# A change to a kernel

A Trainium2 kernel in raw Bass. Each change is traced through the code before it is run; then its result is given, and at the end why.

## The inputs

From the reference program:

~~~python
kernel_name = 'mk_xattn_ffn_d1_seqx_r2_2a8f8b'
~~~

The reference program's inputs, by name, type and shape:

~~~text
x: float32 [32, 256, 512]
ctx_1024: float32 [32, 256, 512]
mask_SxS2_bk0: bool [256, 256]
L0_xattn_wq: float32 [512, 512]
L0_xattn_bq: float32 [512]
L0_xattn_wk: float32 [512, 512]
L0_xattn_bk: float32 [512]
L0_xattn_wv: float32 [512, 512]
L0_xattn_bv: float32 [512]
L0_xattn_wo: float32 [512, 512]
L0_xattn_bo: float32 [512]
L0_ffn_w_gate: float32 [512, 8]
L0_ffn_c_fc: float32 [8, 512, 1536]
L0_ffn_c_proj: float32 [8, 768, 512]
~~~

## The kernel

This version passes the check below. Parts that the changes do not touch are left out, as marked.

~~~python
import concourse.bass as bass
from concourse import mybir
F32 = mybir.dt.float32
F32R = mybir.dt.float32r
BF16 = mybir.dt.bfloat16
I32 = mybir.dt.int32
U32 = mybir.dt.uint32
U8 = mybir.dt.uint8
ALU = mybir.AluOpType
ACT = mybir.ActivationFunctionType
X_AXIS = mybir.AxisListType.X
P = 128
BATCH, SEQ, D = 32, 256, 512
HEADS, DK = 16, 32
TILES = SEQ // P
DC = D // P
HPC = P // DK
TOKENS = BATCH * SEQ
EXPERTS, TOP_K, CAPACITY = 8, 2, 2048
DFF = 3 * D
GATE = DFF // 2
MC = GATE // P
SLOTS = CAPACITY // P
CHUNK = 512
CT = CHUNK // P
CHUNKS = CAPACITY // CHUNK
PIECE = 2
PIECES = MC // PIECE
LN_EPS = 1e-5
MASKED = 1e9
OVER = float(1 << 20)
SCALE = float(DK) ** -0.5
LAG = 3
PASSES = ((0, 0), (0, 1), (1, 0))
HALVES = 2
STACKED = 16 * len(PASSES) * HPC
W_ORDER = (1, 0, 2, 3)
def need(eng, sem, value):
    if isinstance(value, int) and value <= 0:
        return
    eng.wait_ge(sem, value)
def is_step(n, number):
    return isinstance(n, int) and n == number
def settle(eng):
    eng.nop(nofuse=True)
def attention_block(nc, x, ctx_t, mask, w_attn, b_qk, b_v, b_o, w_gate, out, xn2_rows, table):
    from contextlib import ExitStack
    x_rows = x.rearrange("(b t p) d -> b p t d", t=TILES, p=P)
    out_rows = out[0:TOKENS, :].rearrange("(b t p) d -> b p t d", t=TILES, p=P)
    xn2_out = xn2_rows[0:TOKENS, :].rearrange("(b t p) d -> b p t d", t=TILES, p=P)
    with ExitStack() as stack:
        def sb(name, shape, dt=F32):
            return stack.enter_context(nc.sbuf_tensor(name, shape, dt))
        def ps(name, shape):
            return stack.enter_context(nc.psum_tensor(name, shape, F32))
        def sem(name):
            return stack.enter_context(nc.semaphore(name))
        w_hi = sb("w_hi", [P, 4, DC, D], F32R)
        w_lo = sb("w_lo", [P, 4, DC, D], F32R)
        w_parts = (w_hi, w_lo)
        wg = sb("wg", [P, DC, EXPERTS])
        bias_qk = sb("bias_qk", [P, 2, DC])
        bias_v = sb("bias_v", [P, D])
        bias_o = sb("bias_o", [P, D])
        mask_u8 = sb("mask_u8", [P, TILES, SEQ], U8)
        mask_add = sb("mask_add", [P, TILES, SEQ])
        row_any = sb("row_any", [P, TILES])
        ident = sb("ident", [P, P])
        before = sb("before", [P, P], BF16)
        ones = sb("ones", [P, P], BF16)
        expert_ids = sb("expert_ids", [P, EXPERTS])
        list_base = sb("list_base", [P, TILES, EXPERTS])
        half_pow = sb("half_pow", [P, TILES])
        tok_ids = sb("tok_ids", [P, TILES])
        default_rec = sb("default_rec", [P, SLOTS, 2], I32)
        xin = sb("xin", [P, 2, TILES, D])
        xn = sb("xn", [P, TILES, D])
        xt = [sb("xt_hi", [P, DC, SEQ], F32R), sb("xt_lo", [P, DC, SEQ], F32R)]
        x_bo = sb("x_bo", [P, TILES, D])
        zeros = x_bo[:, 0, :]
        cin = sb("cin", [P, DC, SEQ])
        ct = [sb("ct_hi", [P, 2, DC, SEQ], F32R), sb("ct_lo", [P, 2, DC, SEQ], F32R)]
        qk = [sb("qk_hi", [P, 2, DC, SEQ], F32R), sb("qk_lo", [P, 2, DC, SEQ], F32R)]
        stacks = [sb(f"{name}_stack", [len(PASSES) * DK, DC, HPC, SEQ], F32R) for name in "qk"]
        v = sb("v", [P, 2, TILES, D])
        scores_sb = sb("scores_sb", [P, 4, TILES, SEQ])
        neg_scores = scores_sb[:, 0:2]
        probs_t = scores_sb[:, 2:4]
        probs = sb("probs", [P, 4, TILES, SEQ])
        low = sb("low", [P, 4, TILES])
        row_sum = sb("row_sum", [P, 4, TILES])
        row_inv = sb("row_inv", [P, 4, TILES])
        at = [sb("at_hi", [P, DC, SEQ], F32R), sb("at_lo", [P, DC, SEQ], F32R)]
        x2_xn2 = sb("x2_xn2", [P, 2, TILES, D])
        x2, xn2 = x2_xn2[:, 0], x2_xn2[:, 1]
        x2t = x2.rearrange("p t (c i) -> p (t c) i", i=SEQ)
        w_raw = [a.rearrange("p a t (c i) -> p (a t c) i", i=i).rearrange("p (c j) i -> p c (j i)", j=D // i)
                 for a, i in ((x2_xn2, D), (probs, SEQ), (v, D), (scores_sb, SEQ))]
        stats = sb("stats", [P, 2, TILES, 6])
        moments = sb("moments", [P, 2, TILES, 2])
        shifted = sb("shifted", [P, 2, TILES])
        rstd = sb("rstd", [P, 2, TILES])
        logits = sb("logits", [P, TILES, EXPERTS])
        top = sb("top", [P, TILES, 8])
        top_at = sb("top_at", [P, TILES, 8], U32)
        top_id = sb("top_id", [P, TILES, TOP_K])
        chosen = sb("chosen", [P, TILES, TOP_K, EXPERTS])
        member = sb("member", [P, TILES, EXPERTS], BF16)
        members_before = sb("members_before", [P, EXPERTS], BF16)
        fall = sb("fall", [P, TILES, 8])
        weight_exp = sb("weight_exp", [P, TILES, 8])
        weight_sum = sb("weight_sum", [P, TILES])
        weight_inv = sb("weight_inv", [P, TILES])
        over = sb("over", [P, TILES, EXPERTS])
        place = sb("place", [P, TILES, EXPERTS])
        place_k = sb("place_k", [P, TILES, TOP_K, EXPERTS])
        place_f = sb("place_f", [P, TILES, TOP_K])
        place_i = sb("place_i", [P, TILES, TOP_K], I32)
        rec = sb("rec", [P, TILES, TOP_K, 2], I32)
        scores_ps = [ps(f"scores_ps{i}", [P, TILES, SEQ]) for i in range(2)]
        probs_t_ps = [ps(f"probs_t_ps{i}", [P, TILES, SEQ]) for i in range(2)]
        attn_ps = [ps(f"attn_ps{i}", [P, 512]) for i in range(2)]
        bank_a = ps("bank_a", [P, 512])
        bank_b = ps("bank_b", [P, 512])
        setup_loaded = sem("setup_loaded")
# ... lines 126 to 153 left out
        masked = sem("masked")
        exped = sem("exped")
        inverted = sem("inverted")
        normed = sem("normed")
        turned = sem("turned")
        turned_copied = sem("turned_copied")
        attended = sem("attended")
        at_hi_done = sem("at_hi_done")
        at_split = sem("at_split")
        wo_full = sem("wo_full")
        x2_ready = sem("x2_ready")
# ... lines 165 to 184 left out
        def steps(eng, step):
            for n in range(-2, LOOPED):
                step(n, n % 2)
            with eng.Fori(LOOPED // 2, (BATCH - 3) // 2) as j:
                step(j * 2 + 1, 1, inner=True)
                step(j * 2 + 2, 0, inner=True)
            for n in range(BATCH - 3, BATCH + 1):
                step(n, n % 2)
        X, Y = 0, 1
        QK_AT = {1: (1, 0, Y), 2: (1, 1, X), 7: (0, 0, X), 9: (0, 1, Y)}
        WEIGHTS_AT = {5: 2, 6: 3}
        LOOPED = 3
        def bank_of(role, p):
            return (bank_a, bank_b)[(role + p) % 2]
        def has(n, inner, ahead):
            return inner or 0 <= n + ahead < BATCH
        def load_c(eng, n):
            need(eng, ct_split, n * DC)
            settle(eng)
            eng.dma_start(cin[:, :, :], ctx_t[n]).then_inc(c_loaded, 16)
        def load_x(eng, n, p):
            need(eng, xn_ready, n - 1)
            need(eng, xbo_ready, (n - 1) * TILES)
            settle(eng)
            eng.dma_start(xin[:, p, :, :], x_rows[n]).then_inc(x_loaded[p], 16)
        with nc.Block() as block:
            @block.sync
            def _(sp):
                def load_w(i):
                    sp.dma_start(w_raw[i], w_attn[W_ORDER[i]]).then_inc(w_loaded[i], 16)
                def stack_heads(which, n, half):
                    chunks = slice(half * DC // HALVES, (half + 1) * DC // HALVES)
                    need(sp, scored, (n - 1) * HEADS + (half + 1) * HEADS // HALVES)
                    settle(sp)
                    sp.wait_ge((q_ready, k_ready)[which], n * DC + (half + 1) * DC // HALVES)
                    for r in range(HPC):
                        for i, parts in enumerate(PASSES):
                            source = qk[parts[which]][r * DK:(r + 1) * DK, which, chunks, :]
                            sp.dma_start(stacks[which][i * DK:(i + 1) * DK, chunks, r, :].bitcast(F32),
                                         source.bitcast(F32)).then_inc(stacked[which][half], 16)
                def step(n, p, inner=False):
                    if is_step(n, -2):
# ... lines 227 to 241 left out
                        sp.dma_start(xn2_rows[TOKENS:TOKENS + P, :], zeros).then_inc(defaults_stored, 16)
                        return
                    if has(n, inner, 0):
                        stack_heads(1, n, 1)
# ... lines 246 to 254 left out
            def _(pool):
# ... lines 256 to 274 left out
                def records(count, i):
                    t, k = divmod(i, TOP_K)
                    pool.wait_ge(rec_ready, count)
                    settle(pool)
                    nc.gpsimd.indirect_dma_start(
                        out=table[:, :],
                        out_offset=bass.IndirectOffsetOnAxis(ap=place_i[:, t, k:k + 1].bitcast(U32), axis=0),
                        in_=rec[:, t, k, :], in_offset=None, bounds_check=EXPERTS * CAPACITY - 1,
                        oob_is_err=False).then_inc(rec_stored, 16)
                def root(which, count, var_done, shift_done, rstd_done):
                    pool.wait_ge(var_done, count)
                    settle(pool)
                    nc.gpsimd.tensor_scalar(shifted[:, which, :], moments[:, which, :, 1], LN_EPS, 0.0,
                                            ALU.add, ALU.add).then_inc(shift_done, 1)
                    pool.wait_ge(shift_done, count)
                    nc.gpsimd.tensor_tensor(rstd[:, which, :], shifted[:, which, :], half_pow[:, :],
                                            ALU.pow).then_inc(rstd_done, 1)
                def step(n, p, inner=False):
                    q = 1 - p
                    for s in range(HEADS):
                        g = n * HEADS + s
                        if (s == 0 and has(n, inner, -1)) or (s > 0 and has(n, inner, 0)):
                            r = (s - 1) % 4
                            pool.wait_ge(inverted, g)
                            settle(pool)
                            for t in range(TILES):
                                last = nc.gpsimd.tensor_scalar(probs[:, r, t, :], probs[:, r, t, :],
                                                               row_inv[:, r, t:t + 1], 1.0, ALU.mult, ALU.mult)
                            last.then_inc(normed, 1)
# ... lines 304 to 318 left out
                        if s in (6, 8) and has(n, inner, 0):
# ... lines 320 to 326 left out
                            nc.gpsimd.tensor_tensor(x_bo[:, t, :], xin[:, p, t, :], bias_o[:, :],
                                                    ALU.add).then_inc(xbo_ready, 1)
                        if s == (8 if is_step(n, -2) else 13) and has(n, inner, 2):
                            root(0, n + 3, ln1_var, ln1_shift, ln1_rstd)
                        if s < TILES * TOP_K and has(n, inner, -2):
# ... lines 332 to 335 left out
                for i in range(TILES * TOP_K):
                    records(BATCH, i)
                pool.wait_ge(rec_stored, 16 * TILES * TOP_K * BATCH)
            @block.scalar
            def _(act):
                def step(n, p, inner=False):
                    q = 1 - p
                    heads = has(n, inner, 0)
                    proj = has(n, inner, 1)
                    tail = has(n, inner, -1)
                    def weights_hi(i):
                        m = W_ORDER[i]
                        act.wait_ge(w_loaded[i], 16)
                        nc.scalar.activation(w_hi[:, m, :, :], w_raw[i], ACT.Copy,
                                             scale=1.0 if m else -SCALE).then_inc(w_hi_done, 1)
                    if is_step(n, -2):
                        weights_hi(0)
                        weights_hi(1)
                    def attn_hi(group, slot):
                        act.wait_ge(attended, group * HPC + HPC)
                        if slot == 0:
                            need(act, wo_full, n * TILES)
                        nc.scalar.copy(at[0][:, slot, :], attn_ps[slot % 2][:, 0:SEQ]).then_inc(at_hi_done, 1)
                    for s in range(HEADS):
                        g = n * HEADS + s
                        if tail if s < LAG else heads:
                            act.wait_ge(turned, g - LAG + 1)
                            need(act, attended, g - LAG - 1)
                            r = (s - LAG) % 2
                            nc.scalar.copy(probs_t[:, r], probs_t_ps[r][:, :, :]).then_inc(turned_copied, 1)
                        if s == 14 and tail:
                            act.wait_ge(fall_ready, n)
                            nc.scalar.activation(weight_exp[:, :, :], fall[:, :, :], ACT.Exp).then_inc(weight_exped, 1)
                        if heads:
                            act.wait_ge(masked, g + 1)
                            need(act, turned, g - 3)
                            for t in range(TILES):
                                last = nc.scalar.activation(probs[:, s % 4, t, :], neg_scores[:, s % 2, t, :],
                                                            ACT.Exp, scale=-1.0, bias=low[:, s % 4, t:t + 1],
                                                            accum_out=row_sum[:, s % 4, t:t + 1])
                            last.then_inc(exped, 1)
                        if s in (0, 3) and proj:
                            t = s // 3
                            if t == 0:
                                need(act, q_full, (n + 1) * 2)
                            act.wait_ge(xt_full, (n + 1) * TILES + t + 1)
                            nc.scalar.copy(xt[0][:, :, t * P:(t + 1) * P], bank_of((X, Y)[t], p)[:, :].rearrange(
                                "p (c i) -> p c i", c=DC)).then_inc(xt_hi_done, 1)
                        if s in QK_AT and proj:
                            which, half, role = QK_AT[s]
                            act.wait_ge((q_full, k_full)[which], (n + 1) * 2 + half + 1)
                            need(act, stacked[which][half], (n + 1) * STACKED)
                            if is_step(n, -1):
                                act.wait_ge(dve_const, 4)
                                act.wait_ge(setup_loaded, 80)
                            for i in range(2):
                                m = half * 2 + i
                                nc.scalar.activation(qk[0][:, which, m, :],
                                                     bank_of(role, p)[:, i * SEQ:(i + 1) * SEQ], ACT.Identity,
                                                     bias=bias_qk[:, which, m:m + 1]).then_inc(qk_hi_done[which], 1)
                        if is_step(n, -1) and s in WEIGHTS_AT:
                            weights_hi(WEIGHTS_AT[s])
                        if s == LAG and tail:
                            attn_hi(n * DC - 1, DC - 1)
                        if s > LAG and (s - LAG) % HPC == 0 and heads:
                            attn_hi(n * DC + (s - LAG) // HPC - 1, (s - LAG) // HPC - 1)
                        if s in (9, 11) and tail:
                            t = (s - 9) // 2
                            act.wait_ge(x2_stored, n * 16)
                            act.wait_ge(x2t_full, n * TILES - TILES + t + 1)
                            nc.scalar.copy(x2t[:, :, t * P:(t + 1) * P], bank_of(X, p)[:, :].rearrange(
                                "p (c i) -> p c i", c=DC)).then_inc(x2t_ready, 1)
                        if s == 14 and has(n, inner, 3):
                            load_c(act, n + 3)
                        if s == 6 and tail:
                            act.wait_ge(x2_ready, n * TILES)
                            settle(act)
                            act.dma_start(out_rows[n - 1], x2).then_inc(x2_stored, 16)
                        if s == 12 and tail:
                            act.wait_ge(xn2_ready, n)
                            settle(act)
# ... lines 417 to 421 left out
            def _(dve):
                nc.vector.memset(ones[:, :], 1.0).then_inc(dve_const, 1)
                nc.vector.memset(members_before[:, :], 0.0).then_inc(dve_const, 1)
                ROUTE = 16
                LN = 4
                def moments_of(which, chain, base, source, var_done):
                    for t in range(TILES):
                        nc.vector.bn_stats(stats[:, which, t, :], source[:, t, :]).then_inc(chain, 1)
                    dve.wait_ge(chain, base + TILES)
                    settle(dve)
                    for t in range(TILES):
                        last = nc.vector.bn_aggr(moments[:, which, t, :], stats[:, which, t, :])
                    last.then_inc(var_done, 1)
                def normalise(which, source, dst, done):
                    for t in range(TILES):
                        last = nc.vector.tensor_scalar(dst[:, t, :], source[:, t, :], moments[:, which, t, 0:1],
                                                       rstd[:, which, t:t + 1], ALU.subtract, ALU.mult)
                    last.then_inc(done, 1)
                def step(n, p, inner=False):
                    q = 1 - p
                    heads = has(n, inner, 0)
                    proj = has(n, inner, 1)
                    tail = has(n, inner, -1)
                    def split_w(i):
                        m = W_ORDER[i]
                        dve.wait_ge(w_hi_done, i + 1)
                        nc.vector.scalar_tensor_tensor(w_lo[:, m, :, :], w_raw[i], 1.0 if m else -SCALE,
                                                       w_hi[:, m, :, :].bitcast(F32), ALU.mult,
                                                       ALU.subtract).then_inc(w_split, 1)
                    def v_out(t):
                        dve.wait_ge(v_full, (n + 1) * TILES + t + 1)
                        if t == 0:
                            need(dve, attended, n * HEADS)
                        nc.vector.tensor_tensor(v[:, q, t, :], bank_of(Y, p)[:, :], bias_v[:, :],
                                                ALU.add).then_inc(v_ready, 1)
                    def attn_lo(group, slot):
                        dve.wait_ge(at_hi_done, group + 1)
                        nc.vector.tensor_tensor(at[1][:, slot, :], attn_ps[slot % 2][:, 0:SEQ],
                                                at[0][:, slot, :].bitcast(F32), ALU.subtract).then_inc(at_split, 1)
                    for s in range(HEADS):
                        g = n * HEADS + s
                        if heads:
                            dve.wait_ge(scored, g + 1)
                            need(dve, exped, g - 1)
                            settle(dve)
                            for t in range(TILES):
                                last = nc.vector.tensor_tensor_reduce(
                                    out=neg_scores[:, s % 2, t, :], in0=scores_ps[s % 2][:, t, :],
                                    in1=mask_add[:, t, :], scale=row_any[:, t:t + 1], scalar=3e38,
                                    op0=ALU.add, op1=ALU.min, accum_out=low[:, s % 4, t:t + 1])
                            last.then_inc(masked, 1)
                        if (s == 0 and tail) or (s > 0 and heads):
                            r = (s - 1) % 4
                            dve.wait_ge(exped, g)
                            need(dve, normed, g - 4)
                            nc.vector.reciprocal(row_inv[:, r, :], row_sum[:, r, :]).then_inc(inverted, 1)
                        if s in (1, 4) and proj:
                            t = s // 3
                            dve.wait_ge(xt_hi_done, (n + 1) * TILES + t + 1)
                            nc.vector.tensor_tensor(xt[1][:, :, t * P:(t + 1) * P],
                                                    bank_of((X, Y)[t], p)[:, :].rearrange("p (c i) -> p c i", c=DC),
                                                    xt[0][:, :, t * P:(t + 1) * P].bitcast(F32),
                                                    ALU.subtract).then_inc(xt_split, 1)
                        if s - 1 in QK_AT and proj:
                            which, half, role = QK_AT[s - 1]
                            dve.wait_ge(qk_hi_done[which], (n + 1) * DC + half * 2 + 2)
                            for i in range(2):
                                m = half * 2 + i
                                nc.vector.scalar_tensor_tensor(
                                    qk[1][:, which, m, :], bank_of(role, p)[:, i * SEQ:(i + 1) * SEQ],
                                    bias_qk[:, which, m:m + 1], qk[0][:, which, m, :].bitcast(F32), ALU.add,
                                    ALU.subtract).then_inc((q_ready, k_ready)[which], 1)
                        if s == 0 and tail:
                            attn_lo(n * DC - 2, DC - 2)
                        if is_step(n, -1) and s in WEIGHTS_AT:
                            split_w(WEIGHTS_AT[s])
                        if s == LAG and tail:
                            attn_lo(n * DC - 1, DC - 1)
                        if s > LAG + 1 and (s - LAG) % HPC == 1 and heads:
                            attn_lo(n * DC + (s - LAG) // HPC - 1, (s - LAG) // HPC - 1)
                        if s in (4, 5) and tail:
                            t = s - 4
                            dve.wait_ge(wo_full, n * TILES - TILES + t + 1)
# ... lines 505 to 507 left out
                            nc.vector.tensor_tensor(x2[:, t, :], bank_of((X, Y)[t], p)[:, :], x_bo[:, t, :],
                                                    ALU.add).then_inc(x2_ready, 1)
                        if s == 6 and tail:
                            dve.wait_ge(x2_ready, n * TILES)
                            settle(dve)
                            need(dve, xn2_ready, n - 1)
                            moments_of(1, ln2_step, (n - 1) * TILES, x2, ln2_var)
                        if s == 8 and tail:
                            dve.wait_ge(ln2_rstd, n)
                            need(dve, xn2_stored, (n - 1) * 16)
# ... lines 518 to 521 left out
                        if s == 12 and has(n, inner, 2):
# ... lines 523 to 525 left out
                            moments_of(0, ln1_step, (n + 2) * TILES, xin[:, p], ln1_var)
                        if s == 13 and tail:
                            base = (n - 1) * ROUTE
                            dve.wait_ge(logits_full, n)
# ... lines 530 to 556 left out
                            nc.vector.tensor_tensor(member[:, :, :], chosen[:, :, 0, :], chosen[:, :, 1, :],
                                                    ALU.add).then_inc(member_ready, 1)
                        if s == 14 and tail:
                            base = (n - 1) * ROUTE + 7
                            dve.wait_ge(weight_exped, n)
# ... lines 562 to 571 left out
                            dve.wait_ge(route_step, base + 4)
                            nc.vector.tensor_scalar(tok_ids[:, :], tok_ids[:, :], float(SEQ), None,
                                                    ALU.add).then_inc(route_step, 1)
                        if s == 14 and has(n, inner, 2):
# ... lines 576 to 578 left out
                        if s == 15 and proj:
                            v_out(1)
                        if s == 15 and tail:
                            base = (n - 1) * ROUTE + 12
                            dve.wait_ge(place_full, n)
# ... lines 584 to 620 left out
                steps(dve, step)
            @block.tensor
            def _(pe):
                pe.wait_ge(pool_const, 11)
                def transposed(bank, source, t, done):
                    for c in range(DC):
                        last = nc.tensor.transpose(bank[:, c * P:(c + 1) * P], source[:, t, c * P:(c + 1) * P],
                                                   ident[:, :])
                    last.then_inc(done, 1)
                def columns(bank, i, m, matrix, rhs):
                    first = True
                    for c in range(DC):
                        for a, b in PASSES:
                            last = nc.tensor.matmul(bank[:, i * SEQ:(i + 1) * SEQ],
                                                    w_parts[a][:, matrix, c, m * P:(m + 1) * P], rhs[b][:, c, :],
                                                    start=first, stop=(c == DC - 1 and (a, b) == PASSES[-1]))
                            first = False
                    return last
                def rows(bank, matrix, lhs, t, done, chunks=range(DC), split=None, base=0):
                    first = chunks[0] == 0
                    for c in chunks:
                        if split is not None:
                            pe.wait_ge(split, base + c + 1)
                        for a, b in PASSES:
                            last = nc.tensor.matmul(bank[:, :], lhs[a][:, c, t * P:(t + 1) * P],
                                                    w_parts[b][:, matrix, c, :],
                                                    start=first, stop=(c == DC - 1 and (a, b) == PASSES[-1]))
                            first = False
                    if chunks[-1] == DC - 1:
                        last.then_inc(done, 1)
                def step(n, p, inner=False):
                    q = 1 - p
                    heads = has(n, inner, 0)
                    proj = has(n, inner, 1)
                    tail = has(n, inner, -1)
                    xt_rhs = [part[:, :, :] for part in xt]
                    ct_rhs = [part[:, q, :, :] for part in ct]
                    for s in range(HEADS):
                        g = n * HEADS + s
                        if heads:
                            if s % (HEADS // HALVES) == 0:
                                for which in range(2):
                                    pe.wait_ge(stacked[which][s * HALVES // HEADS], (n + 1) * STACKED)
                            need(pe, masked, g - 1)
                            for t in range(TILES):
                                last = nc.tensor.matmul(scores_ps[s % 2][:, t, :],
                                                        stacks[0][:, s // HPC, s % HPC, t * P:(t + 1) * P],
                                                        stacks[1][:, s // HPC, s % HPC, :], start=True, stop=True)
                            last.then_inc(scored, 1)
                        if tail if s < LAG else heads:
                            pe.wait_ge(normed, g - LAG + 1)
                            h = (s - LAG) % HEADS
                            for u in range(TILES):
                                for t in range(TILES):
                                    last = nc.tensor.transpose(probs_t_ps[h % 2][:, u, t * P:(t + 1) * P],
                                                               probs[:, h % 4, t, u * P:(u + 1) * P],
                                                               ident[:, :])
                            last.then_inc(turned, 1)
                        if tail if s <= LAG else heads:
                            h = (s - LAG - 1) % HEADS
                            par, of = (p, n) if s > LAG else (q, n - 1)
                            c, r = h // HPC, (h % HPC) * DK
                            pe.wait_ge(turned_copied, g - LAG)
                            if h % HPC == 0:
                                need(pe, at_split, of * DC + c - 1)
                            if h == 0:
                                pe.wait_ge(v_ready, of * TILES + TILES)
                            for u in range(TILES):
                                last = nc.tensor.matmul(attn_ps[c % 2][r:r + DK, 0:SEQ],
                                                        v[:, par, u, h * DK:(h + 1) * DK],
                                                        probs_t[:, h % 2, u, :],
                                                        start=(u == 0), stop=(u == TILES - 1))
                            last.then_inc(attended, 1)
                        if s == 0 and proj:
                            pe.wait_ge(xn_ready, n + 2)
                            need(pe, v_ready, (n + 1) * TILES)
                            transposed(bank_of(X, p), xn, 0, xt_full)
                        if s == 1 and proj:
                            if is_step(n, -1):
                                pe.wait_ge(w_split, 1)
                            pe.wait_ge(ct_split, (n + 2) * DC)
                            need(pe, q_ready, (n + 1) * DC)
                            need(pe, place_used, n - 1)
                            for i in range(2):
                                last = columns(bank_of(Y, p), i, i, 1, ct_rhs)
                            last.then_inc(k_full, 1)
                        if s == 2 and proj:
                            pe.wait_ge(xt_split, (n + 1) * TILES + 1)
                            for i in range(2):
                                last = columns(bank_of(X, p), i, 2 + i, 1, ct_rhs)
                            last.then_inc(k_full, 1)
                        if s == 3 and proj:
                            pe.wait_ge(k_ready, (n + 1) * DC + 2)
                            transposed(bank_of(Y, p), xn, 1, xt_full)
                        if s == 4 and tail:
                            if is_step(n, 1):
                                pe.wait_ge(w_split, 4)
                            if proj:
                                pe.wait_ge(k_ready, (n + 1) * DC + DC)
                            else:
                                pe.wait_ge(v_ready, BATCH * TILES)
                                need(pe, x2_ready, (n - 1) * TILES)
                            rows(bank_of(X, p), 3, at, 0, wo_full, split=at_split, base=(n - 1) * DC)
                        if s == 5 and tail:
                            if proj:
                                pe.wait_ge(xt_split, (n + 1) * TILES + 2)
                            else:
                                pe.wait_ge(place_used, n - 1)
                            rows(bank_of(Y, p), 3, at, 1, wo_full)
                        if s in (6, 7, 8, 9) and proj:
# ... lines 731 to 735 left out
                            if m % 2 == 0:
                                if tail:
                                    pe.wait_ge(x2_ready, (n - 1) * TILES + m // 2 + 1)
                                elif m == 0:
                                    pe.wait_ge(k_ready, (n + 1) * DC + DC)
                            last = columns(bank_of((X, Y)[m // 2], p), m % 2, m, 0, xt_rhs)
                            if m % 2:
                                last.then_inc(q_full, 1)
                        if s == 9 and tail:
                            pe.wait_ge(xn2_ready, n)
                            if proj:
                                pe.wait_ge(q_ready, (n + 1) * DC + 2)
                            else:
                                pe.wait_ge(x2_ready, (n - 1) * TILES + 1)
                            transposed(bank_of(X, p), xn2, 0, x2t_full)
                        if s == 11 and tail:
                            pe.wait_ge(x2t_ready, (n - 1) * TILES + 1)
                            transposed(bank_of(X, p), xn2, 1, x2t_full)
                        if s == 13 and tail:
                            if is_step(n, 1):
                                pe.wait_ge(setup_loaded, 80)
                                pe.wait_ge(dve_const, 6)
                            pe.wait_ge(x2t_ready, n * TILES)
                            for t in range(TILES):
                                for c in range(DC):
                                    last = nc.tensor.matmul(bank_of(X, p)[:, t * EXPERTS:(t + 1) * EXPERTS],
                                                            x2t[:, c, t * P:(t + 1) * P], wg[:, c, :],
                                                            start=(c == 0), stop=(c == DC - 1))
                            last.then_inc(logits_full, 1)
                        if s in (11, 13, 14) and proj:
# ... lines 766 to 769 left out
                            if s == 13:
                                pe.wait_ge(v_ready, (n + 1) * TILES + 1)
                            rows(bank_of(Y, p), 2, [part[:, q] for part in ct], 0 if s == 11 else 1, v_full,
                                 {11: range(DC), 13: range(DC // 2), 14: range(DC // 2, DC)}[s])
                        if s == 15 and tail:
                            pe.wait_ge(member_ready, n)
                            for t in range(TILES):
                                terms = [(before, member[:, t, :]), (ones, members_before[:, :])]
                                terms += [(ones, member[:, u, :]) for u in range(t)]
                                for i, (a, b) in enumerate(terms):
                                    last = nc.tensor.matmul(bank_of(X, p)[:, t * EXPERTS:(t + 1) * EXPERTS], a[:, :],
                                                            b, start=(i == 0), stop=(i == len(terms) - 1))
                            last.then_inc(place_full, 1)
                steps(pe, step)
def expert_block(nc, c_fc, c_proj, out, xn2_rows, table):
    from contextlib import ExitStack
    with ExitStack() as stack:
        def sb(name, shape, dt=F32):
            return stack.enter_context(nc.sbuf_tensor(name, shape, dt))
        def ps(name, shape):
            return stack.enter_context(nc.psum_tensor(name, shape, F32))
        def sem(name):
            return stack.enter_context(nc.semaphore(name))
# ... lines 793 to 820 left out
        gathered = [sem(f"gathered{i}") for i in range(2)]
        turned = sem("turned2")
        xt_hi_done = sem("xe_hi_done")
        xt_split = sem("xe_split")
# ... lines 825 to 832 left out
        def experts(eng, expert):
            expert(0, False)
            with eng.Fori(1, EXPERTS - 1) as e:
                expert(e, False)
            expert(EXPERTS - 1, True)
        with nc.Block() as block:
# ... lines 839 to 842 left out
                def load_fc(e, j):
                    cols = slice(j * PIECE * P, (j + 1) * PIECE * P)
                    sp.dma_start(fc_raw[:, :, cols], c_fc[e].rearrange(
                        "p c (h i) -> p (c h) i", h=2)[:, :, cols]).then_inc(fc_loaded[j], 16)
# ... lines 847 to 865 left out
            def _(pool):
# ... lines 867 to 871 left out
                def gather(q, i):
                    par = i % 2
                    need(pool, turned, (q - 1) * DC)
                    settle(pool)
                    for t in range(CT):
                        nc.gpsimd.indirect_dma_start(
                            out=xg[:, par, t, :], out_offset=None, in_=xn2_rows[:, :],
                            in_offset=bass.IndirectOffsetOnAxis(
                                ap=gather_ids[:, i * CT + t, 0:1].bitcast(U32), axis=0)).then_inc(gathered[par], 16)
                nc.gpsimd.tensor_copy(gather_ids[:, :, :], lists[:, 0, :, :]).then_inc(ids_ready, 1)
                pool.wait_ge(ids_ready, 1)
                gather(0, 0)
                def expert(e, final):
                    for i in range(CHUNKS):
                        q = e * CHUNKS + i
                        ahead = i < CHUNKS - 1 or not final
                        if i == CHUNKS - 1 and ahead:
                            for par in range(2):
                                pool.wait_ge(gathered[par], e * (8 * CT * CHUNKS) + 8 * CT * CHUNKS)
                            settle(pool)
                            nc.gpsimd.tensor_copy(gather_ids[:, :, :], lists[:, e + 1, :, :]).then_inc(ids_ready, 1)
# ... lines 893 to 915 left out
            def _(act):
                def fc_hi(e, m):
                    act.wait_ge(fc_loaded[m // PIECE], e * 16 + 16)
                    need(act, up_done, e * (CHUNKS * MC) + (m + 1 - MC))
                    cols = slice(m * P, (m + 1) * P)
                    nc.scalar.copy(fc[0][:, :, cols], fc_raw[:, :, cols]).then_inc(fc_hi_done, 1)
                def pj_hi(e, k):
                    act.wait_ge(pj_loaded, e * 16 + 16)
                    need(act, down_done, e * SLOTS)
                    nc.scalar.copy(pj[0][:, k, :], pj_raw[:, k, :]).then_inc(pj_hi_done, 1)
                def turn(q, par, c):
                    need(act, up_done, (q - 1) * MC)
                    act.wait_ge(turned, q * DC + c + 1)
                    nc.scalar.copy(xt[0][:, par, c, :], turn_ps[c % 2][:, :]).then_inc(xt_hi_done, 1)
                fc_hi(0, 0)
                for c in range(DC):
# ... lines 932 to 934 left out
                def expert(e, final):
                    for i in range(CHUNKS):
                        q = e * CHUNKS + i
                        for m in range(MC):
# ... lines 939 to 947 left out
                            need(act, down_done, q * CT)
                            nc.scalar.copy(ht[0][:, m, :], hidden[:, m % 2, :]).then_inc(ht_hi_done, 1)
                        for t in range(CT):
                            if i == CHUNKS - 1 and not final and t < MC // 2:
# ... lines 952 to 960 left out
            def _(dve):
                def low(dst, source, hi, done):
                    nc.vector.tensor_tensor(dst, source, hi.bitcast(F32), ALU.subtract).then_inc(done, 1)
                def fc_lo(e, m):
                    dve.wait_ge(fc_hi_done, e * MC + m + 1)
                    cols = slice(m * P, (m + 1) * P)
                    low(fc[1][:, :, cols], fc_raw[:, :, cols], fc[0][:, :, cols], fc_split)
                def turn(q, par, c):
                    dve.wait_ge(xt_hi_done, q * DC + c + 1)
                    low(xt[1][:, par, c, :], turn_ps[c % 2][:, :], xt[0][:, par, c, :], xt_split)
                fc_lo(0, 0)
                for c in range(DC):
# ... lines 973 to 994 left out
            def _(pe):
                pe.wait_ge(ident_ready, 2)
                def turn(q, e, i, c):
                    if c == 0:
                        pe.wait_ge(gathered[i % 2], e * (8 * CT * CHUNKS) + 16 * CT * (i // 2 + 1))
                    need(pe, xt_split, q * DC + c - 1)
                    for t in range(CT):
                        last = nc.tensor.transpose(turn_ps[c % 2][:, t * P:(t + 1) * P],
                                                   xg[:, i % 2, t, c * P:(c + 1) * P], ident[:, :])
                    last.then_inc(turned, 1)
                for c in range(DC):
                    turn(0, 0, 0, c)
# ... lines 1007 to 1043 left out
def build(nc, x, ctx_t, mask, w_attn, b_qk, b_v, b_o, w_gate, c_fc, c_proj, out):
    xn2_rows = nc.dram_tensor("xn2_rows", [TOKENS + P, D], F32, kind="Internal").ap()
    table = nc.dram_tensor("table", [EXPERTS * CAPACITY, 2], I32, kind="Internal").ap()
    attention_block(nc, x, ctx_t, mask, w_attn, b_qk, b_v, b_o, w_gate, out, xn2_rows, table)
    expert_block(nc, c_fc, c_proj, out, xn2_rows, table)
def kernel(**inputs):
# ... lines 1050 to 1052 left out
    def rows_to_partitions(a, chunks):
        a = a.reshape(a.shape[:-2] + (chunks, P, a.shape[-1]))
        return np.ascontiguousarray(np.swapaxes(a, -3, -2))
# ... lines 1056 to 1071 left out
    args = [nc.dram_tensor(f"in_{n}", a.shape, mybir.dt.from_np(a.dtype), kind="ExternalInput").ap()
            for n, a in arrays.items()]
    out = nc.dram_tensor("out", [TOKENS + P, D], F32, kind="ExternalOutput").ap()
# ... lines 1075 to 1078 left out
~~~

## The check

Each version is built for the chip and then run in the instruction-level simulator with its race detector on. The run must end, and the outputs must be finite and agree with the reference within bounds. A version can fail by a data race, a semaphore race, a deadlock, NaN or inf, wrong values, a read of memory that it has not written, or a refusal by the build. The simulator fills memory that was never written with NaN and refuses most reads of bytes that still belong to an earlier tile. The race detector takes semaphore waits and drains, with what follows from them, as order. Queue order serves between TensorE's matmuls and transposes, except in the row-tile case below; on another engine it does not order a compute instruction's write after an earlier compute instruction's read, whatever the distance. It also counts as data races, when nothing orders them, two engines on one PSUM bank and 32-partition quadrant, reads included; two matmuls from different row tiles of one tiling mode into one bank and quadrant; and two Pool instructions in which different Q7 cores both read or both write the same 16 partitions, the cores being counted from each operand's start partition. A wait on an engine's compute instruction covers its earlier compute instructions. Most reads of SBUF or PSUM bytes last written under another tensor's name are refused, padding included.

## Change 1, to the kernel above

~~~diff
--- before.py
+++ after.py
@@ -35,6 +35,10 @@
 HALVES = 2
 STACKED = 16 * len(PASSES) * HPC
 W_ORDER = (1, 0, 2, 3)
+TURNED = 5
+def turned_slot(head):
+    group, r = divmod(head % HEADS, HPC)
+    return r + HPC if group % 2 and r < TURNED - HPC else r
 def need(eng, sem, value):
     if isinstance(value, int) and value <= 0:
         return
@@ -83,9 +87,7 @@
         qk = [sb("qk_hi", [P, 2, DC, SEQ], F32R), sb("qk_lo", [P, 2, DC, SEQ], F32R)]
         stacks = [sb(f"{name}_stack", [len(PASSES) * DK, DC, HPC, SEQ], F32R) for name in "qk"]
         v = sb("v", [P, 2, TILES, D])
-        scores_sb = sb("scores_sb", [P, 4, TILES, SEQ])
-        neg_scores = scores_sb[:, 0:2]
-        probs_t = scores_sb[:, 2:4]
+        probs_t = sb("probs_t", [P, TURNED, TILES, SEQ])
         probs = sb("probs", [P, 4, TILES, SEQ])
         low = sb("low", [P, 4, TILES])
         row_sum = sb("row_sum", [P, 4, TILES])
@@ -95,7 +97,7 @@
         x2, xn2 = x2_xn2[:, 0], x2_xn2[:, 1]
         x2t = x2.rearrange("p t (c i) -> p (t c) i", i=SEQ)
         w_raw = [a.rearrange("p a t (c i) -> p (a t c) i", i=i).rearrange("p (c j) i -> p c (j i)", j=D // i)
-                 for a, i in ((x2_xn2, D), (probs, SEQ), (v, D), (scores_sb, SEQ))]
+                 for a, i in ((x2_xn2, D), (probs, SEQ), (v, D), (probs_t[:, 0:4], SEQ))]
         stats = sb("stats", [P, 2, TILES, 6])
         moments = sb("moments", [P, 2, TILES, 2])
         shifted = sb("shifted", [P, 2, TILES])
@@ -360,17 +362,17 @@
                         g = n * HEADS + s
                         if tail if s < LAG else heads:
                             act.wait_ge(turned, g - LAG + 1)
-                            need(act, attended, g - LAG - 1)
-                            r = (s - LAG) % 2
-                            nc.scalar.copy(probs_t[:, r], probs_t_ps[r][:, :, :]).then_inc(turned_copied, 1)
+                            h = (s - LAG) % HEADS
+                            back = h % HPC + (HPC if h % HPC < TURNED - HPC else 0)
+                            need(act, attended, g - LAG - back)
+                            nc.scalar.copy(probs_t[:, turned_slot(h)], probs_t_ps[h % 2][:, :, :]).then_inc(turned_copied, 1)
                         if s == 14 and tail:
                             act.wait_ge(fall_ready, n)
                             nc.scalar.activation(weight_exp[:, :, :], fall[:, :, :], ACT.Exp).then_inc(weight_exped, 1)
                         if heads:
                             act.wait_ge(masked, g + 1)
-                            need(act, turned, g - 3)
                             for t in range(TILES):
-                                last = nc.scalar.activation(probs[:, s % 4, t, :], neg_scores[:, s % 2, t, :],
+                                last = nc.scalar.activation(probs[:, s % 4, t, :], probs[:, s % 4, t, :],
                                                             ACT.Exp, scale=-1.0, bias=low[:, s % 4, t:t + 1],
                                                             accum_out=row_sum[:, s % 4, t:t + 1])
                             last.then_inc(exped, 1)
@@ -462,11 +464,11 @@
                         g = n * HEADS + s
                         if heads:
                             dve.wait_ge(scored, g + 1)
-                            need(dve, exped, g - 1)
+                            need(dve, turned, g - 3)
                             settle(dve)
                             for t in range(TILES):
                                 last = nc.vector.tensor_tensor_reduce(
-                                    out=neg_scores[:, s % 2, t, :], in0=scores_ps[s % 2][:, t, :],
+                                    out=probs[:, s % 4, t, :], in0=scores_ps[s % 2][:, t, :],
                                     in1=mask_add[:, t, :], scale=row_any[:, t:t + 1], scalar=3e38,
                                     op0=ALU.add, op1=ALU.min, accum_out=low[:, s % 4, t:t + 1])
                             last.then_inc(masked, 1)
@@ -676,21 +678,21 @@
                                                                probs[:, h % 4, t, u * P:(u + 1) * P],
                                                                ident[:, :])
                             last.then_inc(turned, 1)
-                        if tail if s <= LAG else heads:
-                            h = (s - LAG - 1) % HEADS
+                        if (s - LAG) % HPC == 0 and (tail if s <= LAG else heads):
+                            c = ((s - LAG) // HPC - 1) % DC
                             par, of = (p, n) if s > LAG else (q, n - 1)
-                            c, r = h // HPC, (h % HPC) * DK
                             pe.wait_ge(turned_copied, g - LAG)
-                            if h % HPC == 0:
-                                need(pe, at_split, of * DC + c - 1)
-                            if h == 0:
+                            need(pe, at_split, of * DC + c - 1)
+                            if c == 0:
                                 pe.wait_ge(v_ready, of * TILES + TILES)
                             for u in range(TILES):
-                                last = nc.tensor.matmul(attn_ps[c % 2][r:r + DK, 0:SEQ],
-                                                        v[:, par, u, h * DK:(h + 1) * DK],
-                                                        probs_t[:, h % 2, u, :],
-                                                        start=(u == 0), stop=(u == TILES - 1))
-                            last.then_inc(attended, 1)
+                                for h in range(c * HPC, (c + 1) * HPC):
+                                    r = (h % HPC) * DK
+                                    last = nc.tensor.matmul(attn_ps[c % 2][r:r + DK, 0:SEQ],
+                                                            v[:, par, u, h * DK:(h + 1) * DK],
+                                                            probs_t[:, turned_slot(h), u, :],
+                                                            start=(u == 0), stop=(u == TILES - 1))
+                            last.then_inc(attended, HPC)
                         if s == 0 and proj:
                             pe.wait_ge(xn_ready, n + 2)
                             need(pe, v_ready, (n + 1) * TILES)
~~~

### Trace

1. Hunks in order.
 - New `TURNED = 5` and `turned_slot`: five probs_t slots.
 - `scores_sb` goes. `probs_t` becomes its own SBUF tensor `[P, 5, TILES, SEQ]`.
 - `w_raw[3]` moves from `scores_sb` to `probs_t[:, 0:4]`.
 - ACT: copies probs_t_ps[h % 2] to the new slot with a new `attended` count; the exp becomes in place on `probs`; `need(act, turned, g - 3)` goes.
 - DVE: the masked scores go to `probs[:, s % 4]`, and the wait on `exped` becomes one on `turned`.
 - PE: the attended matmuls run once per four heads, with one `turned_copied` wait and `then_inc(attended, HPC)`.

2. Space and shapes. `scores_sb` held 4 x 2 x 256 x 4 = 8192 bytes per partition; `probs_t` holds 10240. Growth is 2 KiB. `w_raw[3]` still covers 4 x 2 x 256 = 2048 floats = DC x D, so its view is unchanged.

3. Slot map. Heads 0,1,2,3 use slots 0,1,2,3; heads 4,5,6,7 use 4,1,2,3; heads 8..11 use 0,1,2,3; heads 12..15 use 4,1,2,3. Does a copy overwrite a slot still being read? At ACT s = 7 head 4 has back = 4 and waits for attended >= 16n, while slot 4 was last read for head 12 of the previous batch, counted by 16n. At s = 8 head 5 has back = 1 and waits for 16n+4, which group 0 posts. Head 8 waits for 16n+4 and reuses slot 0 of head 0. The slots are covered by `need(act, attended, g - LAG - back)`.

4. Do those waits form a cycle? PE runs group 0 at s = 7 after `pe.wait_ge(turned_copied, g - LAG)`, that is 16n+4, which ACT s = 6 posts (head 3). ACT s = 8 then needs 16n+4 of attended. There is no cycle. At s = 3, c = (0 - 1) % 4 = 3 and `of` = n-1, the last group; at s = 15, c = 2. `attended` reaches 16(n+1) at the next s = 3, where `attn_hi` wants it.

5. The accumulation flags. The loop is now u outside, h inside, so four groups are open together in bank attn_ps[c % 2]. Each writes its own quadrant r = 0, 32, 64, 96. The Trainium skill's PSUM page says a first matmul clears bits per bank and written quadrant, and that groups in different quadrants are independent. No group clears another.

6. Masked scores in `probs`. DVE at head g overwrites slot g % 4, last read by the transpose of head g-4; `need(dve, turned, g - 3)` counts exactly that transpose, which PE makes at step g-1. ACT reads in place after `masked >= g+1`. `low` and `row_sum` of slot s % 4 were last used by head g-4, whose normalising precedes that transpose. The weights staged in `probs` reach scoring through q and k weights that must be split first; the printed part shows w_split 1, and lines 731 to 735 are left out.

7. The removed PE waits. Formerly each PE step s carried `pe.wait_ge(turned_copied, g - LAG)`. Besides the reads of probs_t, that wait protected probs_t_ps: a transpose of head G = g - LAG into probs_t_ps[G % 2] needs the copy of head G-2 finished, turned_copied >= G-1. The wait at step s-1 had value g-1-LAG = G-1, exactly enough. Now only s = 3, 7, 11, 15 wait. Does another chain supply it at the other steps?

8. First trip, n = 0 (tail false, heads true). The s = 3 attention is skipped, so turned_copied is not waited on until s = 7.
 - PE s = 3 transposes head 0 into probs_t_ps[0], s = 4 head 1 into probs_t_ps[1], s = 5 head 2 into probs_t_ps[0].
 - The s = 5 transpose needs ACT's copy of head 0, which ACT issues at step 3 after `turned` >= 1.
 - PE s = 5 waits are masked >= 4 and `pe.wait_ge(normed, g - LAG + 1)`, that is 3.
 - normed 3 is head 2: Pool, after inverted 3, after exped 3, which ACT posts at its step 2, before the step 3 copy.
 - masked 4 is DVE head 3, issued before its step 3 reciprocal; that also reaches back no further than ACT step 1.
 - k_ready at s = 3 comes from DVE step 2, and from ACT step 1. Nothing at s = 4 applies without a tail.
 No printed wait places ACT's copy of head 0 before this transpose.

9. Could a tail or proj wait rescue a middle trip, n = 5? At s = 4 `rows(..., split=at_split, base=(n - 1) * DC)` waits for at_split 20, which follows `attn_hi` at ACT step 3, after the copy of head 0; so s = 5 is ordered there. At s = 6 head 3 goes into probs_t_ps[1] and needs ACT step 4's copy of head 1. By then PE has normed 16n+4 (ACT step 3), masked 16n+5 (DVE step 4's mask, so ACT step 2), and xt_split from s = 5 (ACT step 3). The x2_ready wait at s = 6 comes after the transpose in program order. ACT step 4 is not covered.

10. Further on in that trip. s = 7 transposes head 4 before its own turned_copied wait and needs head 2's copy (ACT step 5); normed 16n+5 reaches only ACT step 4. s = 9 transposes head 6 and needs head 4's copy, ACT step 7; the s = 7 wait covers head 3 only, and normed 16n+7 reaches ACT step 6. In general normed for head G proves ACT step G began its exp, hence copy G-3, while G-2 is required: one short. The last batch has the same pattern at the same steps.

11. What the accesses are. A PE write and a ScalarE read meet on one PSUM bank over all four quadrants: probs_t_ps[i] is `[P, 2, 256]` fp32, 2 KiB, one bank. The PSUM page says that such a pair is not arbitrated and raises a collision. The detector needs only the missing order. Pool lines 304 to 318 and PE lines 731 to 735 are left out and are not assumed to carry it; the latter come after s = 6's transpose in the step.

12. Weighing. The slot map, group waits, PSUM flags and in-place masking hold. The removal of the per-head `turned_copied` wait leaves transposes into probs_t_ps unordered with the ACT copies two heads earlier, first at n = 0, s = 5. The sync gap exists on every schedule, so the forecast is a data race reported on probs_t_ps; wrong numbers would come only as a consequence.

Verdict before the run: it fails with a data race (chance of passing: 5 in 100).

### Result

The version failed with a data race.

~~~text
PsumBankConflict: PSUM bank conflict (core 0): PE WRITE(probs_t_ps0) and the earlier Activation READ(probs_t_ps0) both use PSUM bank 2, partitions 0-31, and nothing orders them: the earlier instruction is Activation instruction #29 and engine PE is only synchronized with Activation instructions through #26.
Prior Instruction I-1738 : ACT TensorCopy wait:S[turned]>=1 out=[dt.float32@probs_t_set:[[2560, 128], [1, 512]]] in=[dt.float32@probs_t_ps0_set:[[512, 128], [1, 512]]]  update:S[turned_copied]++1
Current Instruction I-5348 :  PE Matmult wait:S[normed]>=3 out=[dt.float32@probs_t_ps0_set:[[512, 128], [1, 128]]] in=[dt.float32@ident_set:[[128, 128], [1, 128]], dt.float32@probs_set+1024:[[2048, 128], [1, 128]]] start_tensor_calc=True stop_tensor_calc=True is_transpose=True tile_size=(128, 128) tile_position=(0, 0) 
~~~

## Trying a fix

Steps 7 and 8 found it: at n = 0, s = 5, PE's transpose behind normed >= 3 writes probs_t_ps0, while Activation instruction #29, head 0's copy, may still read it; PE is synchronized only through #26. The transpose needs `turned_copied` at G - 1, or `g - LAG - 1`.

~~~diff
--- before.py
+++ after.py
@@ -671,4 +671,5 @@
                             last.then_inc(scored, 1)
                         if tail if s < LAG else heads:
+                            need(pe, turned_copied, g - LAG - 1)
                             pe.wait_ge(normed, g - LAG + 1)
                             h = (s - LAG) % HEADS
~~~

Each transpose now waits for the copy two heads earlier, the last reader of its bank; the first two need none. No cycle appears: for head 7 at s = 10, ACT's copy of head 5 needs attended 16n+4, which PE posts at s = 7. Grouped reads, slots and in-place masking recount correctly. The remaining risk is an ordering in left-out lines that the removed per-head waits supplied. Chance of passing: 88 in 100.

The patched version passed the check.

The pass confirms that the added wait orders the reported pair and that no second fault shows in the simulator; the patched version was not run on a chip. It cures the fault with exactly the count needed, G - 1, and keeps the grouped attention matmuls, the five slots and the in-place masking. It gives up only the unsafe overlap of a transpose with the copy two heads earlier.

## Why change 1 failed

The deciding rule is the one in the Trainium skill's PSUM page: two engines on one PSUM bank and quadrant need an order between them. Before the change, PE's `pe.wait_ge(turned_copied, g - LAG)` of the previous head step supplied it for probs_t_ps. A chip could be harmed: the page says that the hardware does not arbitrate, raises a collision and corrupts data, and PE could also overwrite a head before it is copied (not run).

The trace in hindsight. Steps 7 and 8 decided it: the count G-1 carried by the removed wait, and the first uncovered transpose at n = 0, s = 5. Step 10's "one short" recounts. Step 9 understates one wait: DVE reaches its step 4 mask only after `attn_lo(n * DC - 1, DC - 1)` at its step 3, which waits for ACT step 3's `attn_hi`, so masked 16n+5 proves ACT step 3 and not only step 2. ACT step 4 stays uncovered, so its conclusion holds. The result confirms the first trip; the middle and last trips of steps 9 and 10 were not run to a report. Steps 6 and 11 rested partly on left-out lines (731 to 735, 304 to 318). The patched version's pass supports, in the simulator, what the trace found sound in slots, flags and in-place masking, and the trace named no second fault.

To carry over. When per-head waits are merged into one per group, list every buffer that each old wait protected, including the PSUM buffer refilled by a later instruction on the waiting engine, and recount whether the remaining semaphores reach the needed copy.
